# A change to a kernel

A Trainium2 kernel in Tile for eight cores. Each change is traced through the code before it is run; then its result is given, and at the end why.

## The reference

~~~python
import numpy as np
import jax
import jax.numpy as jnp
def _softmax(x, axis=-1):
    return jax.nn.softmax(x, axis=axis)
def _gelu(x):
    return jax.nn.gelu(x, approximate=True)
def _silu(x):
    return jax.nn.silu(x)
def _sigmoid(x):
    return jax.nn.sigmoid(x)
def _layernorm(x, axis=-1, eps=1e-05):
    m = jnp.mean(x, axis=axis, keepdims=True)
    v = jnp.var(x, axis=axis, keepdims=True)
    return (x - m) / jnp.sqrt(v + eps)
def _scatter_add(tgt, idx, src, axis=0):
    return tgt.at[idx].add(src)
def _segment_sum(src, seg, n):
    return jax.ops.segment_sum(src, seg, n)
kernel_name = 'mk_adaln_ffn_d1_seqx_r8_42eab4'
def setup_float32(seed: int=0):
    np.random.seed(seed)
    _w = jnp.asarray
    def _rec_inputs():
        import jax
        import jax.numpy as jnp
        _rk = jax.random.key(0)
        x = -0.000125 + 0.9999 * jax.random.normal(jax.random.fold_in(_rk, 1), (64, 32, 512), jnp.float32)
        _lenS = 32 - jax.random.randint(jax.random.fold_in(_rk, 7), (64,), 0, max(1, 32 // 4) + 1, jnp.int32)
        _lenS2 = 32 - jax.random.randint(jax.random.fold_in(_rk, 8), (64,), 0, max(1, 32 // 4) + 1, jnp.int32)
        cond_128 = 0.0061147 + 1.02565 * jax.random.normal(jax.random.fold_in(_rk, 11), (64, 128), jnp.float32)
        return (x, cond_128)
    x, cond_128 = _rec_inputs()
    def _L0_cond_setup():
        import jax, jax.numpy as jnp
        import numpy as np
        K = 8
        T = 1.0
        D_EMBD = 128
        IN_C = 32
        OUT_C = 32
        BS = 32
        H = 512
        HID = 128
        key = jax.random.key(0)
        ks = jax.random.split(key, 10)
        s = lambda fan_in: 1.0 / np.sqrt(fan_in)
        return {'x': jax.random.normal(ks[0], (BS, IN_C, H), dtype=jnp.float32), 'embedding': jax.random.normal(ks[1], (BS, D_EMBD), dtype=jnp.float32), 'W0': jax.random.normal(ks[2], (D_EMBD, HID), dtype=jnp.float32) * s(D_EMBD), 'b0': jnp.zeros((HID,), dtype=jnp.float32), 'W1': jax.random.normal(ks[3], (HID, HID), dtype=jnp.float32) * s(HID), 'b1': jnp.zeros((HID,), dtype=jnp.float32), 'W2': jax.random.normal(ks[4], (HID, K), dtype=jnp.float32) * s(HID), 'b2': jnp.zeros((K,), dtype=jnp.float32), 'weight': jax.random.normal(ks[5], (K, OUT_C, IN_C, 1), dtype=jnp.float32) * s(IN_C), 'bias_k': jax.random.normal(ks[6], (K, OUT_C), dtype=jnp.float32) * 0.1}
    _L0_cond_all = _L0_cond_setup()
    _L0_cond_in = {k: v for k, v in _L0_cond_all.items() if k in ('W0', 'b0', 'W1', 'b1', 'W2', 'b2', 'weight', 'bias_k')}
    del _L0_cond_all
    def _L0_ffn_setup():
        import jax, jax.numpy as jnp
        import numpy as np
        HID, INT, LAT, NE, K = (512, 1024, 256, 8, 2)
        LN_EPS = 1e-05
        def _layernorm(x, gamma, beta):
            mu = jnp.mean(x, axis=-1, keepdims=True)
            var = jnp.var(x, axis=-1, keepdims=True)
            return (x - mu) * jax.lax.rsqrt(var + LN_EPS) * gamma + beta
        key = jax.random.key(0)
        ks = jax.random.split(key, 8)
        s = lambda d: 1.0 / np.sqrt(d)
        return {'hidden_states': jax.random.normal(ks[0], (4, 256, HID), jnp.float32), 'gate_w': jax.random.normal(ks[1], (HID, NE), jnp.float32) * s(HID), 'up_w': jax.random.normal(ks[2], (HID, INT), jnp.float32) * s(HID), 'down_w': jax.random.normal(ks[3], (INT, HID), jnp.float32) * s(INT), 'fc1_w': jax.random.normal(ks[4], (HID, LAT), jnp.float32) * s(HID), 'fc2_w': jax.random.normal(ks[5], (LAT, HID), jnp.float32) * s(LAT), 'expert_w': jax.random.normal(ks[6], (LAT, LAT), jnp.float32), 'ln_gamma': jnp.ones((HID,), jnp.float32), 'ln_beta': jnp.zeros((HID,), jnp.float32)}
    _L0_ffn_all = _L0_ffn_setup()
    _L0_ffn_in = {k: v for k, v in _L0_ffn_all.items() if k in ('gate_w', 'up_w', 'down_w', 'fc1_w', 'fc2_w', 'expert_w', 'ln_gamma', 'ln_beta')}
    del _L0_ffn_all
    return {'x': x, 'cond_128': cond_128, 'L0_cond_W0': _L0_cond_in['W0'], 'L0_cond_b0': _L0_cond_in['b0'], 'L0_cond_W1': _L0_cond_in['W1'], 'L0_cond_b1': _L0_cond_in['b1'], 'L0_cond_W2': _L0_cond_in['W2'], 'L0_cond_b2': _L0_cond_in['b2'], 'L0_cond_weight': _L0_cond_in['weight'], 'L0_cond_bias_k': _L0_cond_in['bias_k'], 'L0_ffn_gate_w': _L0_ffn_in['gate_w'], 'L0_ffn_up_w': _L0_ffn_in['up_w'], 'L0_ffn_down_w': _L0_ffn_in['down_w'], 'L0_ffn_fc1_w': _L0_ffn_in['fc1_w'], 'L0_ffn_fc2_w': _L0_ffn_in['fc2_w'], 'L0_ffn_expert_w': _L0_ffn_in['expert_w'], 'L0_ffn_ln_gamma': _L0_ffn_in['ln_gamma'], 'L0_ffn_ln_beta': _L0_ffn_in['ln_beta']}
def reference_float32(x, cond_128, L0_cond_W0, L0_cond_b0, L0_cond_W1, L0_cond_b1, L0_cond_W2, L0_cond_b2, L0_cond_weight, L0_cond_bias_k, L0_ffn_gate_w, L0_ffn_up_w, L0_ffn_down_w, L0_ffn_fc1_w, L0_ffn_fc2_w, L0_ffn_expert_w, L0_ffn_ln_gamma, L0_ffn_ln_beta):
    import jax
    import jax.numpy as jnp
    def _L0_cond_ref(x, embedding, W0, b0, W1, b1, W2, b2, weight, bias_k):
        import jax, jax.numpy as jnp
        import numpy as np
        K = 8
        T = 1.0
        D_EMBD = 128
        IN_C = 32
        OUT_C = 32
        BS = 32
        H = 512
        HID = 128
        h = jax.nn.gelu(embedding @ W0 + b0, approximate=False)
        h = jax.nn.gelu(h @ W1 + b1, approximate=False)
        att = jax.nn.softmax((h @ W2 + b2) / T, axis=-1)
        agg_w = jnp.einsum('bk,koi->boi', att, weight[..., 0])
        agg_b = att @ bias_k
        out = jnp.einsum('boi,bih->boh', agg_w, x) + agg_b[:, :, None]
        return out
    def _L0_ffn_ref(hidden_states, gate_w, up_w, down_w, fc1_w, fc2_w, expert_w, ln_gamma, ln_beta):
        import jax, jax.numpy as jnp
        import numpy as np
        HID, INT, LAT, NE, K = (512, 1024, 256, 8, 2)
        LN_EPS = 1e-05
        def _layernorm(x, gamma, beta):
            mu = jnp.mean(x, axis=-1, keepdims=True)
            var = jnp.var(x, axis=-1, keepdims=True)
            return (x - mu) * jax.lax.rsqrt(var + LN_EPS) * gamma + beta
        logits = jnp.einsum('bsh,he->bse', hidden_states, gate_w)
        routing_weights, selected_experts = jax.lax.top_k(logits, K)
        h = jax.nn.relu(jnp.einsum('bsh,hi->bsi', hidden_states, up_w)) ** 2
        shared_out = jnp.einsum('bsi,ih->bsh', h, down_w)
        x_latent = jnp.einsum('bsh,hl->bsl', hidden_states, fc1_w)
        expert_out = jnp.einsum('bsl,lm->bsm', x_latent, expert_w)
        moe_out = expert_out * jnp.sum(routing_weights, axis=-1, keepdims=True)
        routed_out = jnp.einsum('bsl,lh->bsh', moe_out, fc2_w)
        return _layernorm(shared_out + routed_out, ln_gamma, ln_beta)
    x = x + _L0_ffn_ref(_L0_cond_ref(x, cond_128, L0_cond_W0, L0_cond_b0, L0_cond_W1, L0_cond_b1, L0_cond_W2, L0_cond_b2, L0_cond_weight, L0_cond_bias_k), L0_ffn_gate_w, L0_ffn_up_w, L0_ffn_down_w, L0_ffn_fc1_w, L0_ffn_fc2_w, L0_ffn_expert_w, L0_ffn_ln_gamma, L0_ffn_ln_beta)
    return x
_drawn_inputs = setup_float32
def setup_float32(seed=0):
    import zlib
    import numpy as np
    out = dict(_drawn_inputs(seed))
    spreads = {'L0_cond_b0': (0.0, 0.1),
     'L0_cond_b1': (0.0, 0.1),
     'L0_cond_b2': (0.0, 0.1),
     'L0_ffn_ln_gamma': (1.0, 0.2),
     'L0_ffn_ln_beta': (0.0, 0.1)}
    factors = {}
    for name, (base, spread) in spreads.items():
        noise = np.random.default_rng([zlib.crc32(name.encode()), seed]).standard_normal(out[name].shape)
        drawn = base * np.exp(spread * noise) if base else spread * noise
        out[name] = jnp.asarray(drawn.astype(out[name].dtype))
    for name, factor in factors.items():
        out[name] = (out[name] * factor).astype(out[name].dtype)
    return out
def setup_inputs():
    return {k: jnp.asarray(v).astype(jnp.bfloat16) for k, v in setup_float32(0).items()}
def reference(**inputs):
    out = reference_float32(**{k: v.astype(jnp.float32) for k, v in inputs.items()})
    return jax.tree.map(lambda v: v.astype(jnp.bfloat16), out)
~~~

## The kernel

This version passes the check below.

~~~python
import concourse.bass as bass
import concourse.tile as tile
from concourse import mybir
from concourse.libnrt import (
    PhysicalAddress,
    get_dma_mask_from_physical,
    logical_to_physical_core_id,
)
BF = mybir.dt.bfloat16
F32 = mybir.dt.float32
ALU = mybir.AluOpType
ACTF = mybir.ActivationFunctionType
AX = mybir.AxisListType
EPS = 1e-5
ARMS = 256
GROUPS = ((1, 2), (4, 5), (3, 6, 7))
def input_shard_spec() -> dict[str, tuple]:
    eight = ("core_a", "core_b", "hbm")
    return {"x": (eight, None, None), "cond_128": (eight, None)}
def _root(arm):
    lg = arm.logical - arm.logical % 8
    phys = logical_to_physical_core_id(lg, arm.node_id_4, trn_type="TRN2")
    mask = get_dma_mask_from_physical(int(arm) % 128, phys)
    return PhysicalAddress.from_phys(phys), mask
def _arriving(ranks):
    p0 = logical_to_physical_core_id(0, 0, trn_type="TRN2")
    masks = [get_dma_mask_from_physical(logical_to_physical_core_id(k, 0, trn_type="TRN2"), p0) for k in ranks]
    return sum(bin(m).count("1") for m in masks)
def kernel(tc: tile.TileContext, ins: dict, outs: list) -> None:
    nc = tc.nc
    with (
        tc.tile_pool(name="w", bufs=1) as wp,
        tc.tile_pool(name="s", bufs=1) as sp,
        tc.tile_pool(name="ps_a", bufs=2, space=bass.MemoryType.PSUM) as ps_a,
        tc.tile_pool(name="ps_u", bufs=4, space=bass.MemoryType.PSUM) as ps_u,
        tc.tile_pool(name="ps_z", bufs=2, space=bass.MemoryType.PSUM) as ps_z,
        nc.allow_non_contiguous_dma(reason="small transposed loads"),
        nc.allow_low_precision("bf16 operands of matmuls"),
        tc.manual_schedule(),
    ):
        _body(tc, nc, ins, outs[0], wp, sp, ps_a, ps_u, ps_z)
def _body(tc, nc, ins, out, wp, sp, ps_a, ps_u, ps_z):
    x, cond = ins["x"], ins["cond_128"]
    POOL, SP, ACT = mybir.EngineType.Pool, mybir.EngineType.SP, mybir.EngineType.Activation
    pe, act, dve, pool = nc.tensor, nc.scalar, nc.vector, nc.gpsimd
    recv = [wp.tile([128, 8, 512], BF, name=f"recv{t}") for t in range(2)]
    outsb = [wp.tile([128, 512], BF, name=f"outsb{t}") for t in range(2)]
    condT = sp.tile([128, 8], BF, name="condT")
    w0 = sp.tile([128, 128], BF, name="w0")
    w1 = sp.tile([128, 128], BF, name="w1")
    w2 = sp.tile([128, 8], BF, name="w2")
    b0 = sp.tile([128, 1], BF, name="b0")
    b1 = sp.tile([128, 1], BF, name="b1")
    b2 = sp.tile([1, 8], BF, name="b2")
    wk = sp.tile([128, 2, 32], BF, name="wk")
    bk = sp.tile([8, 32], BF, name="bk")
    gw = sp.tile([128, 4, 8], BF, name="gw")
    x_sb = wp.tile([128, 2, 512], BF, name="x_sb")
    fc1 = wp.tile([128, 4, 256], BF, name="fc1")
    ew = wp.tile([128, 2, 256], BF, name="ew")
    fc2 = wp.tile([128, 2, 512], BF, name="fc2")
    up = [wp.tile([128, 4, 512], BF, name=f"up{i}") for i in range(2)]
    dn = [wp.tile([128, 4, 512], BF, name=f"dn{i}") for i in range(2)]
    gam = wp.tile([128, 512], BF, name="gam")
    bet = wp.tile([128, 512], BF, name="bet")
    ident = sp.tile([128, 128], BF, name="ident")
    warm = sp.tile([128, 512], BF, name="warm")
    sel4 = sp.tile([128, 4], BF, name="sel4")
    selb = sp.tile([8, 8, 128], BF, name="selb")
    onerow = sp.tile([1, 128], BF, name="onerow")
    epst = sp.tile([128, 1], F32, name="epst")
    dum = sp.tile([128, 1], F32, name="dum")
    nc.sync.dma_start(out=condT[:], in_=cond[:, :].rearrange("b d -> d b"))
    act.dma_start(out=w0[:], in_=ins["L0_cond_W0"][:, :])
    pool.dma_start(out=b0[:], in_=ins["L0_cond_b0"][:].rearrange("(p o) -> p o", o=1))
    dve.memset(warm[:], 0.0)
    dve.memset(epst[:], EPS)
    dve.memset(ident[:], 1.0)
    dve.memset(sel4[:], 1.0)
    dve.memset(onerow[:], 1.0)
    dve.memset(selb[:], 1.0)
    nc.sync.dma_start(out=w1[:], in_=ins["L0_cond_W1"][:, :])
    act.dma_start(out=w2[:], in_=ins["L0_cond_W2"][:, :])
    pool.dma_start(out=b1[:], in_=ins["L0_cond_b1"][:].rearrange("(p o) -> p o", o=1))
    act.dma_start(out=wk[:], in_=ins["L0_cond_weight"][:, :, :, :].rearrange("(c k) o i u -> (k o) c (i u)", c=2))
    nc.sync.dma_start(out=x_sb[:], in_=x[:, :, :].rearrange("(g b) i h -> (b i) g h", g=2))
    act.activation(out=dum[:], in_=epst[:], func=ACTF.Gelu)
    pool.dma_start(out=b2[:], in_=ins["L0_cond_b2"][:].rearrange("(o k) -> o k", o=1))
    pool.affine_select(out=ident[:], in_=ident[:], pattern=[[-1, 128]], compare_op=ALU.is_equal,
                       fill=0.0, base=0, channel_multiplier=1)
    pool.affine_select(out=sel4[:], in_=sel4[:], pattern=[[-32, 4]], compare_op=ALU.is_equal,
                       fill=0.0, base=0, channel_multiplier=1)
    pool.affine_select(out=selb[:], in_=selb[:], pattern=[[-1, 8], [0, 128]], compare_op=ALU.is_equal,
                       fill=0.0, base=0, channel_multiplier=1)
    pool.dma_start(out=bk[:], in_=ins["L0_cond_bias_k"][:, :])
    pool.dma_start(out=gw[:], in_=ins["L0_ffn_gate_w"][:, :].rearrange("(j p) e -> p j e", p=128))
    pool.dma_start(out=gam[:], in_=ins["L0_ffn_ln_gamma"][:].partition_broadcast(128))
    pool.dma_start(out=bet[:], in_=ins["L0_ffn_ln_beta"][:].partition_broadcast(128))
    nc.sync.dma_start(out=ew[:], in_=ins["L0_ffn_expert_w"][:, :].rearrange("(j p) m -> p j m", p=128))
    nc.sync.dma_start(out=fc2[:], in_=ins["L0_ffn_fc2_w"][:, :].rearrange("(j p) m -> p j m", p=128))
    upv = ins["L0_ffn_up_w"][:, :].rearrange("(j p) m -> p j m", p=128)
    for i in range(2):
        nc.sync.dma_start(out=up[i][:], in_=upv[:, :, i * 512:(i + 1) * 512])
    nc.sync.dma_start(out=fc1[:], in_=ins["L0_ffn_fc1_w"][:, :].rearrange("(j p) m -> p j m", p=128))
    dnv = ins["L0_ffn_down_w"][:, :].rearrange("(i j p) m -> i p j m", p=128, i=2)
    for i in range(2):
        nc.sync.dma_start(out=dn[i][:], in_=dnv[i])
    wz = ps_z.tile([128, 512], F32, name="z")
    def dummy(n, count=1):
        for _ in range(count):
            pe.matmul(wz[:, :n], lhsT=warm[:, :128], rhs=warm[:, :n], start=True, stop=True)
    dummy(256, 9)
    h1p = ps_a.tile([128, 8], F32, name="a")
    pe.matmul(h1p[:], lhsT=w0[:], rhs=condT[:], start=True, stop=True)
    h1 = sp.tile([128, 8], BF, name="h1")
    act.activation(out=h1[:], in_=h1p[:], func=ACTF.Gelu, bias=b0[:, 0:1])
    dummy(128, 4)
    h2p = ps_a.tile([128, 8], F32, name="a")
    pe.matmul(h2p[:], lhsT=w1[:], rhs=h1[:], start=True, stop=True)
    h2 = sp.tile([128, 8, 32], BF, name="h2")
    act.activation(out=h2[:], in_=h2p[:].unsqueeze(2).to_broadcast([128, 8, 32]), func=ACTF.Gelu, bias=b1[:, 0:1])
    act.activation(out=dum[:], in_=epst[:], func=ACTF.Exp)
    wkr = sp.tile([128, 2, 4, 32], BF, name="wkr")
    dve.tensor_copy(out=wkr[:], in_=wk[:].unsqueeze(2).to_broadcast([128, 2, 4, 32]))
    wtp = ps_u.tile([128, 8, 32], F32, name="u")
    for c in range(2):
        pe.matmul(wtp[:, 4 * c:4 * c + 4, :].rearrange("p k o -> p (k o)"),
                  lhsT=wkr[:, c].rearrange("p b i -> p (b i)"), rhs=ident[:],
                  start=True, stop=True, skip_group_check=True)
    wt = sp.tile([128, 32, 8], BF, name="wt")
    dve.tensor_copy(out=wt[:].rearrange("p o k -> p k o"), in_=wtp[:])
    dummy(128, 2)
    lg = ps_a.tile([128, 2, 8], F32, name="a")
    for g in range(2):
        pe.matmul(lg[:, g, :], lhsT=h2[:, 4 * g:4 * g + 4, :].rearrange("p b i -> p (b i)"), rhs=w2[:],
                  start=True, stop=False, skip_group_check=True)
        pe.matmul(lg[:, g, :], lhsT=onerow[:], rhs=b2[:], start=False, stop=True, skip_group_check=True)
    mx = sp.tile([128, 2], F32, name="mx")
    dve.tensor_reduce(out=mx[:], in_=lg[:], axis=AX.X, op=ALU.max, negate=True)
    es = sp.tile([128, 2, 8], F32, name="es")
    sm = sp.tile([128, 2], F32, name="smx")
    for g in range(2):
        act.activation(out=es[:, g, :], in_=lg[:, g, :], func=ACTF.Exp, bias=mx[:, g:g + 1], accum_out=sm[:, g:g + 1])
    et = sp.tile([128, 2, 256], BF, name="et")
    etp = ps_u.tile([128, 2, 256], F32, name="u")
    for mj in range(2):
        for lj in range(2):
            pe.matmul(etp[:, mj, lj * 128:(lj + 1) * 128], lhsT=ew[:, lj, mj * 128:(mj + 1) * 128],
                      rhs=ident[:], start=True, stop=True, skip_group_check=True)
    act.copy(out=et[:], in_=etp[:])
    rs = sp.tile([128, 2], F32, name="rs")
    dve.reciprocal(out=rs[:], in_=sm[:])
    att = sp.tile([128, 2, 8], BF, name="att")
    dve.tensor_tensor(out=att[:], in0=es[:], in1=rs[:].unsqueeze(2).to_broadcast([128, 2, 8]), op=ALU.mult)
    atp = ps_a.tile([8, 8], F32, name="a")
    for g in range(2):
        pe.matmul(atp[:, 4 * g:4 * g + 4], lhsT=att[:, g, :], rhs=sel4[:], start=True, stop=True, skip_group_check=True)
    attT = sp.tile([8, 8], BF, name="attT")
    act.copy(out=attT[:], in_=atp[:])
    ag = sp.tile([128, 2, 32], BF, name="ag")
    for g in range(2):
        pr = sp.tile([128, 32, 8], BF, name=f"pr{g}")
        dve.tensor_tensor(out=pr[:], in0=wt[:], in1=att[:, g, :].unsqueeze(1).to_broadcast([128, 32, 8]), op=ALU.mult)
        dve.tensor_reduce(out=ag[:, g, :], in_=pr[:], axis=AX.X, op=ALU.add)
    bip = ps_a.tile([8, 32], F32, name="a")
    pe.matmul(bip[:], lhsT=attT[:], rhs=bk[:], start=True, stop=True)
    bi = sp.tile([8, 32], BF, name="bi")
    act.copy(out=bi[:], in_=bip[:])
    mm = wp.tile([128, 2, 512], BF, name="mm")
    for lj in range(2):
        mp = ps_u.tile([128, 512], F32, name="u")
        for mj in range(2):
            pe.matmul(mp[:], lhsT=et[:, mj, lj * 128:(lj + 1) * 128], rhs=fc2[:, mj, :], start=mj == 0, stop=mj == 1)
        if lj == 0:
            bbp = ps_a.tile([128, 256], F32, name="a")
            for b in range(8):
                pe.matmul(bbp[:, b * 32:(b + 1) * 32], lhsT=selb[:, b, :], rhs=bi[:], start=True, stop=True,
                          skip_group_check=True)
            bb = sp.tile([128, 2, 4, 32], F32, name="bb")
            act.copy(out=bb[:].rearrange("p g b o -> p (g b o)"), in_=bbp[:])
        act.copy(out=mm[:, lj, :], in_=mp[:])
    act.activation(out=dum[:], in_=epst[:], func=ACTF.Sqrt)
    xcT = wp.tile([128, 4, 2, 4, 32], BF, name="xcT")
    xps = [ps_u.tile([128, 4, 2, 32], F32, name="u") for _ in range(4)]
    for g in range(2):
        for j in range(4):
            for b in range(4):
                pe.matmul(xps[b][:, j, g, :], lhsT=x_sb[32 * b:32 * b + 32, g, j * 128:(j + 1) * 128],
                          rhs=ag[32 * b:32 * b + 32, g, :], start=True, stop=True, skip_group_check=True)
    for b in range(4):
        dve.tensor_tensor(out=xcT[:, :, :, b, :], in0=xps[b][:],
                          in1=bb[:, :, b, :].unsqueeze(1).to_broadcast([128, 4, 2, 32]), op=ALU.add)
    xcT = xcT[:].rearrange("p j g b o -> p j (g b o)")
    gp = ps_a.tile([128, 2, 8], F32, name="a")
    for t in range(2):
        for j in range(4):
            pe.matmul(gp[:, t, :], lhsT=xcT[:, j, t * 128:(t + 1) * 128], rhs=gw[:, j, :],
                      start=j == 0, stop=j == 3, skip_group_check=True)
    gs = sp.tile([128, 2, 8], F32, name="gs")
    act.copy(out=gs[:], in_=gp[:])
    top = sp.tile([128, 2, 8], F32, name="top")
    rw = sp.tile([128, 2], F32, name="rw")
    rwr = sp.tile([128, 2, 128], BF, name="rwr")
    for t in range(2):
        dve.max(out=top[:, t, :], in_=gs[:, t, :])
    dve.tensor_tensor(out=rw[:], in0=top[:, :, 0], in1=top[:, :, 1], op=ALU.add)
    dve.tensor_copy(out=rwr[:], in_=rw[:].unsqueeze(2).to_broadcast([128, 2, 128]))
    r2 = wp.tile([128, 8, 256], BF, name="r2")
    rb = sp.tile([128, 256], F32, name="rb")
    for cc in range(4):
        u = ps_u.tile([128, 2, 256], F32, name="u")
        for c2 in range(2):
            c = cc * 2 + c2
            for j in range(4):
                pe.matmul(u[:, c2, :], lhsT=up[c // 4][:, j, (c % 4) * 128:(c % 4 + 1) * 128],
                          rhs=xcT[:, j, :], start=j == 0, stop=j == 3, skip_group_check=True)
        r1 = sp.tile([128, 2, 256], BF, name=f"r1_{cc}")
        act.activation(out=r1[:], in_=u[:], func=ACTF.Relu)
        dve.tensor_tensor(out=r2[:, 2 * cc:2 * cc + 2, :], in0=r1[:], in1=r1[:], op=ALU.mult)
        if cc == 1:
            rbp = ps_a.tile([128, 256], F32, name="a")
            for t in range(2):
                pe.matmul(rbp[:, t * 128:(t + 1) * 128], lhsT=rwr[:, t, :], rhs=ident[:], start=True, stop=True,
                          skip_group_check=True)
            act.copy(out=rb[:], in_=rbp[:])
    xl = wp.tile([128, 2, 256], BF, name="xl")
    xlp = ps_u.tile([128, 2, 256], F32, name="u")
    for l in range(2):
        for j in range(4):
            pe.matmul(xlp[:, l, :], lhsT=fc1[:, j, l * 128:(l + 1) * 128], rhs=xcT[:, j, :],
                      start=j == 0, stop=j == 3, skip_group_check=True)
    dve.tensor_tensor(out=xl[:], in0=xlp[:], in1=rb[:].unsqueeze(1).to_broadcast([128, 2, 256]), op=ALU.mult)
    xb = wp.tile([128, 2, 512], F32, name="xb")
    pool.tensor_tensor(out=xb[:], in0=x_sb[:], in1=bet[:].unsqueeze(1).to_broadcast([128, 2, 512]), op=ALU.add)
    ov = out[:, :, :].rearrange("b i h -> (b i) h").rearrange("(r t p) h -> t p r h", t=2, p=128)
    with tc.collective(replica_groups=[list(range(8))], shared_outs=[recv[0][:], recv[1][:]],
                       sems=2 * len(GROUPS)) as cc_:
        for t in range(2):
            z = ps_z.tile([128, 512], F32, name="z")
            for c in range(8):
                pe.matmul(z[:], lhsT=r2[:, c, t * 128:(t + 1) * 128], rhs=dn[c // 4][:, c % 4, :],
                          start=c == 0, stop=False)
            for l in range(2):
                pe.matmul(z[:], lhsT=xl[:, l, t * 128:(t + 1) * 128], rhs=mm[:, l, :], start=False, stop=l == 1)
            st = sp.tile([128, 6], F32, name=f"st{t}")
            dve.bn_stats(out=st[:], in_=z[:])
            mv = sp.tile([128, 2], F32, name=f"mv{t}")
            dve.bn_aggr(out=mv[:], in_=st[:])
            sd = sp.tile([128, 1], F32, name=f"sd{t}")
            act.activation(out=sd[:], in_=mv[:, 1:2], func=ACTF.Sqrt, bias=epst[:])
            tt = wp.tile([128, 512], F32, name=f"tt{t}")
            dve.scalar_tensor_tensor(out=tt[:], in0=z[:], scalar=mv[:, 0:1], in1=gam[:], op0=ALU.subtract, op1=ALU.mult)
            rstd = sp.tile([128, 1], F32, name=f"rstd{t}")
            dve.reciprocal(out=rstd[:], in_=sd[:])
            dve.scalar_tensor_tensor(out=outsb[t][:], in0=tt[:], scalar=rstd[:], in1=xb[:, t, :], op0=ALU.mult, op1=ALU.add)
            for arm in tc.SwitchCoreId([POOL, SP], n=ARMS):
                r = arm.logical % 8
                if r == 0:
                    nc.sync.dma_start(out=ov[t, :, 0, :], in_=outsb[t][:])
                    if t == 0:
                        cc_.wait_entry_barrier(synchronizes=[recv[0][:], recv[1][:]])
                    for q, ranks in enumerate(GROUPS):
                        cc_.wait_inc(cc_.sems[t * len(GROUPS) + q], _arriving(ranks),
                                     acquire=[recv[t][:, k, :] for k in ranks])
                        lo = ranks[0]
                        if ranks[-1] - lo == len(ranks) - 1:
                            nc.sync.dma_start(out=ov[t, :, lo:ranks[-1] + 1, :], in_=recv[t][:, lo:ranks[-1] + 1, :])
                        else:
                            nc.sync.dma_start(out=ov[t, :, 3, :], in_=recv[t][:, 3, :])
                            nc.sync.dma_start(out=ov[t, :, 6:8, :], in_=recv[t][:, 6:8, :])
                else:
                    q = [r in ranks for ranks in GROUPS].index(True)
                    pa, m = _root(arm)
                    cc_.remote_dma(recv[t][:, r, :], outsb[t][:], remote_sem=cc_.sems[t * len(GROUPS) + q],
                                   pid=pa.pnc, routing_id=pa.rid, dma_engine_mask=m)
~~~

## The check

Each version is built for the chip and then run in the instruction-level simulator with its race detector on. The run must end, and the outputs must be finite and agree with the reference within bounds. A version can fail by a data race, a semaphore race, a deadlock, NaN or inf, wrong values, a read of memory that it has not written, or a refusal by the build. The simulator fills memory that was never written with NaN and refuses most reads of bytes that still belong to an earlier tile. Tile gives a tile its slot at its first write; tiles of one tag take their slots in the order in which the code first writes them, while other ready work may be reordered; a deadlock over slots is found when the kernel is built.

## Change 1, to the kernel above

~~~diff
--- before.py
+++ after.py
@@ -41,8 +41,8 @@
         _body(tc, nc, ins, outs[0], wp, sp, ps_a, ps_u, ps_z)
 def _body(tc, nc, ins, out, wp, sp, ps_a, ps_u, ps_z):
     x, cond = ins["x"], ins["cond_128"]
-    POOL, SP, ACT = mybir.EngineType.Pool, mybir.EngineType.SP, mybir.EngineType.Activation
-    pe, act, dve, pool = nc.tensor, nc.scalar, nc.vector, nc.gpsimd
+    POOL, SP = mybir.EngineType.Pool, mybir.EngineType.SP
+    pe, act, dve, pool, sync = nc.tensor, nc.scalar, nc.vector, nc.gpsimd, nc.sync
     recv = [wp.tile([128, 8, 512], BF, name=f"recv{t}") for t in range(2)]
     outsb = [wp.tile([128, 512], BF, name=f"outsb{t}") for t in range(2)]
     condT = sp.tile([128, 8], BF, name="condT")
@@ -64,138 +64,153 @@
     gam = wp.tile([128, 512], BF, name="gam")
     bet = wp.tile([128, 512], BF, name="bet")
     ident = sp.tile([128, 128], BF, name="ident")
-    warm = sp.tile([128, 512], BF, name="warm")
-    sel4 = sp.tile([128, 4], BF, name="sel4")
-    selb = sp.tile([8, 8, 128], BF, name="selb")
-    onerow = sp.tile([1, 128], BF, name="onerow")
+    warm = sp.tile([128, 256], BF, name="warm")
+    ones = sp.tile([128, 128], BF, name="ones")
     epst = sp.tile([128, 1], F32, name="epst")
-    dum = sp.tile([128, 1], F32, name="dum")
-    nc.sync.dma_start(out=condT[:], in_=cond[:, :].rearrange("b d -> d b"))
+    sync.dma_start(out=condT[:], in_=cond[:, :].rearrange("b d -> d b"))
     act.dma_start(out=w0[:], in_=ins["L0_cond_W0"][:, :])
     pool.dma_start(out=b0[:], in_=ins["L0_cond_b0"][:].rearrange("(p o) -> p o", o=1))
+    act.preload_act_table_set("gelu_and_others")
     dve.memset(warm[:], 0.0)
+    dve.memset(ident[:], 1.0)
+    dve.memset(ones[:], 1.0)
     dve.memset(epst[:], EPS)
-    dve.memset(ident[:], 1.0)
-    dve.memset(sel4[:], 1.0)
-    dve.memset(onerow[:], 1.0)
-    dve.memset(selb[:], 1.0)
-    nc.sync.dma_start(out=w1[:], in_=ins["L0_cond_W1"][:, :])
-    act.dma_start(out=w2[:], in_=ins["L0_cond_W2"][:, :])
+    sync.dma_start(out=w1[:], in_=ins["L0_cond_W1"][:, :])
     pool.dma_start(out=b1[:], in_=ins["L0_cond_b1"][:].rearrange("(p o) -> p o", o=1))
-    act.dma_start(out=wk[:], in_=ins["L0_cond_weight"][:, :, :, :].rearrange("(c k) o i u -> (k o) c (i u)", c=2))
-    nc.sync.dma_start(out=x_sb[:], in_=x[:, :, :].rearrange("(g b) i h -> (b i) g h", g=2))
-    act.activation(out=dum[:], in_=epst[:], func=ACTF.Gelu)
-    pool.dma_start(out=b2[:], in_=ins["L0_cond_b2"][:].rearrange("(o k) -> o k", o=1))
+    act.dma_start(out=ew[:], in_=ins["L0_ffn_expert_w"][:, :].rearrange("(j p) m -> p j m", p=128))
+    sync.dma_start(out=wk[:], in_=ins["L0_cond_weight"][:, :, :, :].rearrange("(c k) o i u -> (k o) c (i u)", c=2))
+    pool.dma_start(out=w2[:], in_=ins["L0_cond_W2"][:, :])
     pool.affine_select(out=ident[:], in_=ident[:], pattern=[[-1, 128]], compare_op=ALU.is_equal,
                        fill=0.0, base=0, channel_multiplier=1)
-    pool.affine_select(out=sel4[:], in_=sel4[:], pattern=[[-32, 4]], compare_op=ALU.is_equal,
-                       fill=0.0, base=0, channel_multiplier=1)
-    pool.affine_select(out=selb[:], in_=selb[:], pattern=[[-1, 8], [0, 128]], compare_op=ALU.is_equal,
-                       fill=0.0, base=0, channel_multiplier=1)
+    pool.dma_start(out=b2[:], in_=ins["L0_cond_b2"][:].rearrange("(o k) -> o k", o=1))
+    sync.dma_start(out=x_sb[:], in_=x[:, :, :].rearrange("(g b) i h -> (b i) g h", g=2))
     pool.dma_start(out=bk[:], in_=ins["L0_cond_bias_k"][:, :])
     pool.dma_start(out=gw[:], in_=ins["L0_ffn_gate_w"][:, :].rearrange("(j p) e -> p j e", p=128))
+    sync.dma_start(out=fc2[:], in_=ins["L0_ffn_fc2_w"][:, :].rearrange("(j p) m -> p j m", p=128))
+    pool.dma_start(out=bet[:], in_=ins["L0_ffn_ln_beta"][:].partition_broadcast(128))
     pool.dma_start(out=gam[:], in_=ins["L0_ffn_ln_gamma"][:].partition_broadcast(128))
-    pool.dma_start(out=bet[:], in_=ins["L0_ffn_ln_beta"][:].partition_broadcast(128))
-    nc.sync.dma_start(out=ew[:], in_=ins["L0_ffn_expert_w"][:, :].rearrange("(j p) m -> p j m", p=128))
-    nc.sync.dma_start(out=fc2[:], in_=ins["L0_ffn_fc2_w"][:, :].rearrange("(j p) m -> p j m", p=128))
     upv = ins["L0_ffn_up_w"][:, :].rearrange("(j p) m -> p j m", p=128)
     for i in range(2):
-        nc.sync.dma_start(out=up[i][:], in_=upv[:, :, i * 512:(i + 1) * 512])
-    nc.sync.dma_start(out=fc1[:], in_=ins["L0_ffn_fc1_w"][:, :].rearrange("(j p) m -> p j m", p=128))
+        sync.dma_start(out=up[i][:], in_=upv[:, :, i * 512:(i + 1) * 512])
     dnv = ins["L0_ffn_down_w"][:, :].rearrange("(i j p) m -> i p j m", p=128, i=2)
+    sync.dma_start(out=fc1[:], in_=ins["L0_ffn_fc1_w"][:, :].rearrange("(j p) m -> p j m", p=128))
     for i in range(2):
-        nc.sync.dma_start(out=dn[i][:], in_=dnv[i])
+        sync.dma_start(out=dn[i][:], in_=dnv[i])
     wz = ps_z.tile([128, 512], F32, name="z")
     def dummy(n, count=1):
         for _ in range(count):
             pe.matmul(wz[:, :n], lhsT=warm[:, :128], rhs=warm[:, :n], start=True, stop=True)
-    dummy(256, 9)
+    dummy(256, 10)
     h1p = ps_a.tile([128, 8], F32, name="a")
     pe.matmul(h1p[:], lhsT=w0[:], rhs=condT[:], start=True, stop=True)
     h1 = sp.tile([128, 8], BF, name="h1")
     act.activation(out=h1[:], in_=h1p[:], func=ACTF.Gelu, bias=b0[:, 0:1])
-    dummy(128, 4)
+    dummy(256, 2)
     h2p = ps_a.tile([128, 8], F32, name="a")
     pe.matmul(h2p[:], lhsT=w1[:], rhs=h1[:], start=True, stop=True)
+    h2s = sp.tile([128, 8], BF, name="h2s")
+    act.activation(out=h2s[:], in_=h2p[:], func=ACTF.Gelu, bias=b1[:, 0:1])
+    act.preload_act_table_set("natural_log_exp_and_others")
+    wkr = sp.tile([128, 2, 4, 32], BF, name="wkr")
     h2 = sp.tile([128, 8, 32], BF, name="h2")
-    act.activation(out=h2[:], in_=h2p[:].unsqueeze(2).to_broadcast([128, 8, 32]), func=ACTF.Gelu, bias=b1[:, 0:1])
-    act.activation(out=dum[:], in_=epst[:], func=ACTF.Exp)
-    wkr = sp.tile([128, 2, 4, 32], BF, name="wkr")
     dve.tensor_copy(out=wkr[:], in_=wk[:].unsqueeze(2).to_broadcast([128, 2, 4, 32]))
+    dve.tensor_copy(out=h2[:], in_=h2s[:].unsqueeze(2).to_broadcast([128, 8, 32]))
     wtp = ps_u.tile([128, 8, 32], F32, name="u")
     for c in range(2):
         pe.matmul(wtp[:, 4 * c:4 * c + 4, :].rearrange("p k o -> p (k o)"),
                   lhsT=wkr[:, c].rearrange("p b i -> p (b i)"), rhs=ident[:],
                   start=True, stop=True, skip_group_check=True)
-    wt = sp.tile([128, 32, 8], BF, name="wt")
-    dve.tensor_copy(out=wt[:].rearrange("p o k -> p k o"), in_=wtp[:])
-    dummy(128, 2)
+    dummy(256, 2)
     lg = ps_a.tile([128, 2, 8], F32, name="a")
     for g in range(2):
         pe.matmul(lg[:, g, :], lhsT=h2[:, 4 * g:4 * g + 4, :].rearrange("p b i -> p (b i)"), rhs=w2[:],
                   start=True, stop=False, skip_group_check=True)
-        pe.matmul(lg[:, g, :], lhsT=onerow[:], rhs=b2[:], start=False, stop=True, skip_group_check=True)
-    mx = sp.tile([128, 2], F32, name="mx")
-    dve.tensor_reduce(out=mx[:], in_=lg[:], axis=AX.X, op=ALU.max, negate=True)
-    es = sp.tile([128, 2, 8], F32, name="es")
-    sm = sp.tile([128, 2], F32, name="smx")
-    for g in range(2):
-        act.activation(out=es[:, g, :], in_=lg[:, g, :], func=ACTF.Exp, bias=mx[:, g:g + 1], accum_out=sm[:, g:g + 1])
-    et = sp.tile([128, 2, 256], BF, name="et")
+        pe.matmul(lg[:, g, :], lhsT=ones[0:1, :], rhs=b2[:], start=False, stop=True, skip_group_check=True)
     etp = ps_u.tile([128, 2, 256], F32, name="u")
     for mj in range(2):
         for lj in range(2):
             pe.matmul(etp[:, mj, lj * 128:(lj + 1) * 128], lhsT=ew[:, lj, mj * 128:(mj + 1) * 128],
                       rhs=ident[:], start=True, stop=True, skip_group_check=True)
+    dummy(256, 2)
+    wt = sp.tile([128, 32, 8], BF, name="wt")
+    dve.tensor_copy(out=wt[:].rearrange("p o k -> p k o"), in_=wtp[:])
+    mx = sp.tile([128, 2], F32, name="mx")
+    dve.tensor_reduce(out=mx[:], in_=lg[:], axis=AX.X, op=ALU.max)
+    ls = sp.tile([128, 2, 8], F32, name="ls")
+    dve.tensor_tensor(out=ls[:], in0=lg[:], in1=mx[:].unsqueeze(2).to_broadcast([128, 2, 8]), op=ALU.subtract)
+    es = sp.tile([128, 2, 8], BF, name="es")
+    act.activation(out=es[:], in_=ls[:], func=ACTF.Exp)
+    et = sp.tile([128, 2, 256], BF, name="et")
     act.copy(out=et[:], in_=etp[:])
+    pr = sp.tile([128, 2, 32, 8], BF, name="pr")
+    sm = sp.tile([128, 2], F32, name="smx")
     rs = sp.tile([128, 2], F32, name="rs")
+    red = sp.tile([128, 2, 32], F32, name="red")
+    ag = sp.tile([128, 2, 32], BF, name="ag")
+    dve.tensor_tensor(out=pr[:, 0], in0=wt[:], in1=es[:, 0, :].unsqueeze(1).to_broadcast([128, 32, 8]), op=ALU.mult)
+    dve.tensor_reduce(out=sm[:], in_=es[:], axis=AX.X, op=ALU.add)
+    dve.tensor_reduce(out=red[:, 0], in_=pr[:, 0], axis=AX.X, op=ALU.add)
     dve.reciprocal(out=rs[:], in_=sm[:])
-    att = sp.tile([128, 2, 8], BF, name="att")
-    dve.tensor_tensor(out=att[:], in0=es[:], in1=rs[:].unsqueeze(2).to_broadcast([128, 2, 8]), op=ALU.mult)
-    atp = ps_a.tile([8, 8], F32, name="a")
-    for g in range(2):
-        pe.matmul(atp[:, 4 * g:4 * g + 4], lhsT=att[:, g, :], rhs=sel4[:], start=True, stop=True, skip_group_check=True)
-    attT = sp.tile([8, 8], BF, name="attT")
-    act.copy(out=attT[:], in_=atp[:])
-    ag = sp.tile([128, 2, 32], BF, name="ag")
-    for g in range(2):
-        pr = sp.tile([128, 32, 8], BF, name=f"pr{g}")
-        dve.tensor_tensor(out=pr[:], in0=wt[:], in1=att[:, g, :].unsqueeze(1).to_broadcast([128, 32, 8]), op=ALU.mult)
-        dve.tensor_reduce(out=ag[:, g, :], in_=pr[:], axis=AX.X, op=ALU.add)
-    bip = ps_a.tile([8, 32], F32, name="a")
-    pe.matmul(bip[:], lhsT=attT[:], rhs=bk[:], start=True, stop=True)
-    bi = sp.tile([8, 32], BF, name="bi")
-    act.copy(out=bi[:], in_=bip[:])
+    dve.tensor_tensor(out=pr[:, 1], in0=wt[:], in1=es[:, 1, :].unsqueeze(1).to_broadcast([128, 32, 8]), op=ALU.mult)
+    dve.tensor_scalar(out=ag[:, 0], in0=red[:, 0], scalar1=rs[:, 0:1], scalar2=None, op0=ALU.mult)
+    dve.tensor_reduce(out=red[:, 1], in_=pr[:, 1], axis=AX.X, op=ALU.add)
+    dve.tensor_scalar(out=ag[:, 1], in0=red[:, 1], scalar1=rs[:, 1:2], scalar2=None, op0=ALU.mult)
+    esp = ps_a.tile([8, 256], F32, name="a")
+    for g in range(2):
+        pe.matmul(esp[:, g * 128:(g + 1) * 128], lhsT=es[:, g, :], rhs=ident[:], start=True, stop=True,
+                  skip_group_check=True)
+    esT = sp.tile([8, 256], BF, name="esT")
+    act.copy(out=esT[:], in_=esp[:])
+    mps = [ps_z.tile([128, 512], F32, name="z") for _ in range(2)]
+    abp = ps_a.tile([128, 2, 32], F32, name="a")
+    for mj in range(2):
+        pe.matmul(mps[0][:], lhsT=et[:, mj, 0:128], rhs=fc2[:, mj, :], start=mj == 0, stop=mj == 1)
+    for g in range(2):
+        pe.matmul(abp[:, g, :], lhsT=esT[:, g * 128:(g + 1) * 128], rhs=bk[:], start=True, stop=True,
+                  skip_group_check=True)
+    agb = sp.tile([128, 2, 32], BF, name="agb")
+    for g in range(2):
+        act.activation(out=agb[:, g, :], in_=abp[:, g, :], func=ACTF.Copy, scale=rs[:, g:g + 1])
+    xcT = wp.tile([128, 4, 2, 4, 32], BF, name="xcT")
+    xps = [ps_u.tile([128, 2, 4, 32], F32, name="u") for _ in range(4)]
+    for g in range(2):
+        for j in range(4):
+            for b in range(4):
+                pe.matmul(xps[b][:, g, j, :], lhsT=x_sb[32 * b:32 * b + 32, g, j * 128:(j + 1) * 128],
+                          rhs=ag[32 * b:32 * b + 32, g, :], start=g == 0 and j == 0, stop=False, skip_group_check=True)
+        for j in range(4):
+            for b in range(4):
+                pe.matmul(xps[b][:, g, j, :], lhsT=ones[32 * b:32 * b + 1, :], rhs=agb[32 * b:32 * b + 1, g, :],
+                          start=False, stop=True, skip_group_check=True)
+        for b in range(4):
+            if b < 2:
+                act.copy(out=xcT[:, :, g, b, :], in_=xps[b][:, g])
+            else:
+                dve.tensor_copy(out=xcT[:, :, g, b, :], in_=xps[b][:, g])
+        if g == 0:
+            for mj in range(2):
+                pe.matmul(mps[1][:], lhsT=et[:, mj, 128:256], rhs=fc2[:, mj, :], start=mj == 0, stop=mj == 1)
     mm = wp.tile([128, 2, 512], BF, name="mm")
     for lj in range(2):
-        mp = ps_u.tile([128, 512], F32, name="u")
-        for mj in range(2):
-            pe.matmul(mp[:], lhsT=et[:, mj, lj * 128:(lj + 1) * 128], rhs=fc2[:, mj, :], start=mj == 0, stop=mj == 1)
-        if lj == 0:
-            bbp = ps_a.tile([128, 256], F32, name="a")
-            for b in range(8):
-                pe.matmul(bbp[:, b * 32:(b + 1) * 32], lhsT=selb[:, b, :], rhs=bi[:], start=True, stop=True,
-                          skip_group_check=True)
-            bb = sp.tile([128, 2, 4, 32], F32, name="bb")
-            act.copy(out=bb[:].rearrange("p g b o -> p (g b o)"), in_=bbp[:])
-        act.copy(out=mm[:, lj, :], in_=mp[:])
-    act.activation(out=dum[:], in_=epst[:], func=ACTF.Sqrt)
-    xcT = wp.tile([128, 4, 2, 4, 32], BF, name="xcT")
-    xps = [ps_u.tile([128, 4, 2, 32], F32, name="u") for _ in range(4)]
-    for g in range(2):
-        for j in range(4):
-            for b in range(4):
-                pe.matmul(xps[b][:, j, g, :], lhsT=x_sb[32 * b:32 * b + 32, g, j * 128:(j + 1) * 128],
-                          rhs=ag[32 * b:32 * b + 32, g, :], start=True, stop=True, skip_group_check=True)
-    for b in range(4):
-        dve.tensor_tensor(out=xcT[:, :, :, b, :], in0=xps[b][:],
-                          in1=bb[:, :, b, :].unsqueeze(1).to_broadcast([128, 4, 2, 32]), op=ALU.add)
-    xcT = xcT[:].rearrange("p j g b o -> p j (g b o)")
+        act.copy(out=mm[:, lj, :], in_=mps[lj][:])
+    xc2 = xcT[:].rearrange("p j g b o -> p j (g b o)")
+    def xc(j, t):
+        return xc2[:, j, t * 128:(t + 1) * 128]
+    r2 = wp.tile([128, 2, 8, 128], BF, name="r2")
+    def up_half(t, h):
+        u = ps_u.tile([128, 4, 128], F32, name="u")
+        for c in range(4):
+            for j in range(4):
+                pe.matmul(u[:, c, :], lhsT=up[h][:, j, c * 128:(c + 1) * 128], rhs=xc(j, t),
+                          start=j == 0, stop=j == 3, skip_group_check=True)
+        r1 = sp.tile([128, 4, 128], BF, name=f"r1_{t}{h}")
+        act.activation(out=r1[:], in_=u[:], func=ACTF.Relu)
+        dve.tensor_tensor(out=r2[:, t, 4 * h:4 * h + 4, :], in0=r1[:], in1=r1[:], op=ALU.mult)
+    up_half(0, 0)
     gp = ps_a.tile([128, 2, 8], F32, name="a")
     for t in range(2):
         for j in range(4):
-            pe.matmul(gp[:, t, :], lhsT=xcT[:, j, t * 128:(t + 1) * 128], rhs=gw[:, j, :],
-                      start=j == 0, stop=j == 3, skip_group_check=True)
+            pe.matmul(gp[:, t, :], lhsT=xc(j, t), rhs=gw[:, j, :], start=j == 0, stop=j == 3, skip_group_check=True)
     gs = sp.tile([128, 2, 8], F32, name="gs")
     act.copy(out=gs[:], in_=gp[:])
     top = sp.tile([128, 2, 8], F32, name="top")
@@ -205,31 +220,21 @@
         dve.max(out=top[:, t, :], in_=gs[:, t, :])
     dve.tensor_tensor(out=rw[:], in0=top[:, :, 0], in1=top[:, :, 1], op=ALU.add)
     dve.tensor_copy(out=rwr[:], in_=rw[:].unsqueeze(2).to_broadcast([128, 2, 128]))
-    r2 = wp.tile([128, 8, 256], BF, name="r2")
+    up_half(0, 1)
+    rbp = ps_a.tile([128, 256], F32, name="a")
+    for t in range(2):
+        pe.matmul(rbp[:, t * 128:(t + 1) * 128], lhsT=rwr[:, t, :], rhs=ident[:], start=True, stop=True,
+                  skip_group_check=True)
     rb = sp.tile([128, 256], F32, name="rb")
-    for cc in range(4):
-        u = ps_u.tile([128, 2, 256], F32, name="u")
-        for c2 in range(2):
-            c = cc * 2 + c2
-            for j in range(4):
-                pe.matmul(u[:, c2, :], lhsT=up[c // 4][:, j, (c % 4) * 128:(c % 4 + 1) * 128],
-                          rhs=xcT[:, j, :], start=j == 0, stop=j == 3, skip_group_check=True)
-        r1 = sp.tile([128, 2, 256], BF, name=f"r1_{cc}")
-        act.activation(out=r1[:], in_=u[:], func=ACTF.Relu)
-        dve.tensor_tensor(out=r2[:, 2 * cc:2 * cc + 2, :], in0=r1[:], in1=r1[:], op=ALU.mult)
-        if cc == 1:
-            rbp = ps_a.tile([128, 256], F32, name="a")
-            for t in range(2):
-                pe.matmul(rbp[:, t * 128:(t + 1) * 128], lhsT=rwr[:, t, :], rhs=ident[:], start=True, stop=True,
-                          skip_group_check=True)
-            act.copy(out=rb[:], in_=rbp[:])
+    act.copy(out=rb[:], in_=rbp[:])
     xl = wp.tile([128, 2, 256], BF, name="xl")
     xlp = ps_u.tile([128, 2, 256], F32, name="u")
     for l in range(2):
         for j in range(4):
-            pe.matmul(xlp[:, l, :], lhsT=fc1[:, j, l * 128:(l + 1) * 128], rhs=xcT[:, j, :],
+            pe.matmul(xlp[:, l, :], lhsT=fc1[:, j, l * 128:(l + 1) * 128], rhs=xc2[:, j, :],
                       start=j == 0, stop=j == 3, skip_group_check=True)
     dve.tensor_tensor(out=xl[:], in0=xlp[:], in1=rb[:].unsqueeze(1).to_broadcast([128, 2, 256]), op=ALU.mult)
+    up_half(1, 0)
     xb = wp.tile([128, 2, 512], F32, name="xb")
     pool.tensor_tensor(out=xb[:], in0=x_sb[:], in1=bet[:].unsqueeze(1).to_broadcast([128, 2, 512]), op=ALU.add)
     ov = out[:, :, :].rearrange("b i h -> (b i) h").rearrange("(r t p) h -> t p r h", t=2, p=128)
@@ -237,26 +242,28 @@
                        sems=2 * len(GROUPS)) as cc_:
         for t in range(2):
             z = ps_z.tile([128, 512], F32, name="z")
-            for c in range(8):
-                pe.matmul(z[:], lhsT=r2[:, c, t * 128:(t + 1) * 128], rhs=dn[c // 4][:, c % 4, :],
-                          start=c == 0, stop=False)
-            for l in range(2):
-                pe.matmul(z[:], lhsT=xl[:, l, t * 128:(t + 1) * 128], rhs=mm[:, l, :], start=False, stop=l == 1)
+            lin = [(xl[:, l, t * 128:(t + 1) * 128], mm[:, l, :]) for l in range(2)]
+            ffn = [(r2[:, t, c, :], dn[c // 4][:, c % 4, :]) for c in range(8)]
+            parts = lin + ffn
+            for i, (a, b) in enumerate(parts):
+                pe.matmul(z[:], lhsT=a, rhs=b, start=i == 0, stop=i == 9)
+            if t == 0:
+                up_half(1, 1)
             st = sp.tile([128, 6], F32, name=f"st{t}")
             dve.bn_stats(out=st[:], in_=z[:])
             mv = sp.tile([128, 2], F32, name=f"mv{t}")
             dve.bn_aggr(out=mv[:], in_=st[:])
-            sd = sp.tile([128, 1], F32, name=f"sd{t}")
-            act.activation(out=sd[:], in_=mv[:, 1:2], func=ACTF.Sqrt, bias=epst[:])
+            lv = sp.tile([128, 1], F32, name=f"lv{t}")
+            act.activation(out=lv[:], in_=mv[:, 1:2], func=ACTF.Ln, bias=epst[:])
+            rstd = sp.tile([128, 1], F32, name=f"rstd{t}")
+            act.activation(out=rstd[:], in_=lv[:], func=ACTF.Exp, scale=-0.5)
             tt = wp.tile([128, 512], F32, name=f"tt{t}")
             dve.scalar_tensor_tensor(out=tt[:], in0=z[:], scalar=mv[:, 0:1], in1=gam[:], op0=ALU.subtract, op1=ALU.mult)
-            rstd = sp.tile([128, 1], F32, name=f"rstd{t}")
-            dve.reciprocal(out=rstd[:], in_=sd[:])
             dve.scalar_tensor_tensor(out=outsb[t][:], in0=tt[:], scalar=rstd[:], in1=xb[:, t, :], op0=ALU.mult, op1=ALU.add)
             for arm in tc.SwitchCoreId([POOL, SP], n=ARMS):
                 r = arm.logical % 8
                 if r == 0:
-                    nc.sync.dma_start(out=ov[t, :, 0, :], in_=outsb[t][:])
+                    sync.dma_start(out=ov[t, :, 0, :], in_=outsb[t][:])
                     if t == 0:
                         cc_.wait_entry_barrier(synchronizes=[recv[0][:], recv[1][:]])
                     for q, ranks in enumerate(GROUPS):
@@ -264,10 +271,10 @@
                                      acquire=[recv[t][:, k, :] for k in ranks])
                         lo = ranks[0]
                         if ranks[-1] - lo == len(ranks) - 1:
-                            nc.sync.dma_start(out=ov[t, :, lo:ranks[-1] + 1, :], in_=recv[t][:, lo:ranks[-1] + 1, :])
+                            sync.dma_start(out=ov[t, :, lo:ranks[-1] + 1, :], in_=recv[t][:, lo:ranks[-1] + 1, :])
                         else:
-                            nc.sync.dma_start(out=ov[t, :, 3, :], in_=recv[t][:, 3, :])
-                            nc.sync.dma_start(out=ov[t, :, 6:8, :], in_=recv[t][:, 6:8, :])
+                            sync.dma_start(out=ov[t, :, 3, :], in_=recv[t][:, 3, :])
+                            sync.dma_start(out=ov[t, :, 6:8, :], in_=recv[t][:, 6:8, :])
                 else:
                     q = [r in ranks for ranks in GROUPS].index(True)
                     pa, m = _root(arm)
~~~

### Trace

1. The hunks, in order.
 - Names: `ACT` goes and `sync` comes.
 - Tiles: `warm` becomes [128,256], `ones` [128,128] is added, and `sel4`, `selb`, `onerow` and `dum` go.
 - Loads change queue (`ew` to ACT, `wk` to SP, `w2` to Pool). Two `preload_act_table_set` calls replace the dummy activations.
 - `h2` is computed small as `h2s` and broadcast by DVE.
 - Softmax keeps unnormalised bf16 `es`, and `rs` is applied to `red` and `abp`.
 - Bias goes through `esp`, `esT`, `abp`, `agb` and a K=1 matmul into `xps`.
 - `mps` takes tag "z". `xps` becomes [128,2,4,32] with one start per bank.
 - `r2` becomes [128,2,8,128], filled by `up_half(t, h)`.
 - z accumulates `lin` before `ffn`. rstd becomes Exp(-0.5·Ln(var+eps)).
 - The collective part changes only `nc.sync` to `sync`.

2. Is a removed name still read? `dum` appeared in three activations, all deleted. `sel4` fed `atp`, `selb` fed `bbp`, `onerow` fed the b2 matmul, and all three uses are gone or replaced by `ones[0:1, :]`. `att`, `bi` and `bb` have no reader left. `ACT` has none either, since `SwitchCoreId([POOL, SP], n=ARMS)` names the other two. `ones` is written whole by `dve.memset(ones[:], 1.0)` before its first reader. `dummy` reads at most `warm[:, :256]`, which fits.

3. Do the table sets hold the functions used? After the first preload come Gelu calls. After the second come Exp, Copy, Relu and Ln. The Trainium skill's ScalarE page lists `natural_log_exp_and_others` as holding exp and ln, with copy and relu as filler in every set. It also says a back-end pass puts a load before any activation that needs one. The method's body is not printed, so its acceptance is a residual risk.

4. Softmax layout. `lg[:, g, :]` holds the logits of batch 4g+b on every partition 32b+i. `ls = lg - mx` has one PSUM input and one SBUF input, which is legal for DVE. `es` is at most 1. `sm` sums the same bf16 `es`, so numerator and denominator agree. `red[:,g]` sums wt[p,o,k]·es[p,g,k] over k, and `ag[:, g]` is that times `rs[:, g:g+1]`, an fp32 pointer scalar. Both halves of `pr`, `red` and `ag` are written before they are read. This equals the old `ag` up to rounding.

5. Bias. `esp[:, g*128:(g+1)*128]` is es[:,g,:].T @ ident, hence [8,128], on disjoint columns without accumulation. `abp[:, g, :]` contracts 8 values of k with `bk` to give [128,32]: partition 32b+i carries batch 4g+b's unnormalised bias. `agb` scales it by `rs` of that same partition. Row 32b of `agb` is therefore the right bias for (g,b). The Copy activation takes a [128,1] scale, and the ScalarE page allows a per-partition scale operand.

6. Do the `xps` flags lose a partial sum? Take b=2. At g=0, j=0 the matmul has start=True: its output is 128 partitions × 32 columns, so it clears bits of the whole bank in all four quadrants and overwrites its 32 columns. At j=1..3 start is False, the columns' bits are clear, and the write overwrites. Next `ones[64:65, :]` × `agb[64:65, 0, :]` adds on set bits for j=0..3. At g=1, j=0 start is False again; columns 128..159 are still unwritten, so it overwrites, and the later K=1 matmul adds. No second start hits the bank. This matches the Trainium skill's PSUM page, which allows `first_mm` only on the first matmul in a bank, with disjoint columns for later groups.

7. Do different row tiles write one bank? For b=3 the x operand is partitions 96..127 and the bias operand is partition 96: both row group 3, both into `xps[3]`. Each b has its own tile, hence its own bank. lhsT and rhs start at the same partition, one of 0/32/64/96. K is 32 or 1, and M is 128.

8. Can PE at g=1 collide with readers of g=0? `act.copy(out=xcT[:, :, 0, b, :], in_=xps[b][:, 0])` reads the bank that PE then writes at `xps[b][:, 1]`. The columns are disjoint but the bank is one. Tile orders same-bank accesses of two engines within a tensor, so the g=1 matmul waits for that copy. The copies depend only on g=0 matmuls already issued, so no cycle follows.

9. Tag "u", 4 slots, in first-write order: wtp 0, etp 1, xps[0] 2, xps[1] 3, xps[2] takes wtp's after `wt` is copied, xps[3] takes etp's after `et`. Both copies precede in code and need nothing from xps. Then u(0,0), u(0,1), xlp and u(1,0) take the four xps banks after the g=1 copies, and u(1,1) takes a bank after an earlier Relu. All releases lie earlier in code. No deadlock.

10. Tag "a", 2 slots: h1p, h2p, lg (after `h1`), esp (after `h2s`), abp (after `mx` and `ls`), gp (after `esT`), rbp (after both `agb`). Each release is earlier in code.

11. Tag "z", 2 slots: wz, mps[0], mps[1], z0, z1. Does a live wz block mps[1]? The last `dummy(256, 2)` stands before `wt`, and mps[1] is first written after the g=0 copies, so wz is finished. z0 and z1 wait for the two `mm` copies, both issued before the up projections. The total stays 2+4+2 = 8 banks.

12. `xcT` shapes: `xps[b][:, g]` is [128,4,32] and so is `xcT[:, :, g, b, :]`. With `xc2` in order (g b o), columns t·128.. are g=t, so `xc(j, t)` selects token half t. All four b of both g are written before `up_half(0, 0)`.

13. `r2`: `up_half(t, h)` uses `up[h][:, j, c*128:...]` and writes r2[:,t,4h+c]. z reads `r2[:, t, c, :]` with `dn[c // 4][:, c % 4, :]`, the same INT chunk. For t=0, chunks 0..7 exist before z0. `up_half(1, 1)` follows z0's matmuls and precedes z1's, which need it. In u, each c completes j=0..3 before the next start clears bits, so finished sums survive as data.

14. z counts: 2+8 = 10 parts, start at i=0 and stop at i=9. `xl` and `mm` are complete before use. rstd = (var+eps)^-0.5, with the argument of Ln positive. `lv` and `rstd` are written before being read. Shared semaphores, `_arriving` counts and `acquire` lists are untouched.

15. Weighing. No fault was found. The riskiest new access is the accumulation into `xps[b]` across both g with a read between; `start=g == 0 and j == 0` on disjoint columns, with Tile's same-bank ordering, closes it. What remains is the builder's acceptance of the preload call and of K=1 operands at partition 96. The forecast is a pass.

Verdict before the run: it passes the check (chance of passing: 86 in 100).

### Result

The version passed the check.

## Why change 1 passed

A near version gave wrong values:

~~~text
AssertionError: relative error 7.174495e-01 > 2e-2
assert 0.7174494846317346 < 0.02
~~~

From that version to this one (the hunks that bear on the fault; 7 others are left out):

~~~diff
--- before.py
+++ after.py
@@ -177,5 +178,5 @@
             for b in range(4):
                 pe.matmul(xps[b][:, g, j, :], lhsT=x_sb[32 * b:32 * b + 32, g, j * 128:(j + 1) * 128],
-                          rhs=ag[32 * b:32 * b + 32, g, :], start=True, stop=False, skip_group_check=True)
+                          rhs=ag[32 * b:32 * b + 32, g, :], start=g == 0 and j == 0, stop=False, skip_group_check=True)
         for j in range(4):
             for b in range(4):
~~~

The easiest place to break is the `xps` accumulation. One bank `xps[b]` holds eight column blocks of 32 (g, j). In each g pass all four x matmuls come first, and the four bias matmuls on the same blocks follow with `start=False`. The bank must therefore keep the written-bits of blocks j=0..3 until their bias arrives. `start=g == 0 and j == 0` clears the bits once per bank. Later blocks find clear bits and overwrite, and each bias matmul finds set bits and adds.

The near version has `start=True` on every x matmul. The deciding rule is the Trainium skill's PSUM page: a starting matmul clears the bits of the whole 2 KiB bank on the quadrants it writes, here all four. So j=1 clears j=0's bits, and so on. After j=3 only that block is marked. The bias then overwrites blocks 0, 1 and 2 and adds only to block 3, in both g passes. Six of eight blocks lose the x product, which fits the large finite error 7.174495e-01. The seven other hunks are not printed, and nothing here rests on them. In the passing version's `lg`, each group finishes before the next start, so its two starts are sound.

The trace in hindsight. The forecast was right. Step 6 decided it: it followed the bits of `xps` through j=0..3, the bias matmuls and g=1, and recounted the g=1 block as columns 128..159, which the shape [128,2,4,32] gives. Step 3 rested on the unprinted body of `preload_act_table_set`, and step 15 left open that call and the one-row operands at partition 96; the pass settles both for the build and simulator, while a chip was not run. Step 8 relied on Tile ordering two engines on one bank; the clean race detector agrees.

To carry over. When a change lets several column blocks of one PSUM bank wait for a second matmul, list every start flag in that bank in issue order. While such an addition is pending, no later matmul may start on the same quadrants of that bank, since a later start makes the pending additions overwrite.
